# A change to a kernel

A Trainium2 kernel in raw Bass. Each change is traced through the code before it is run; then its result is given, and at the end why.

## The kernel

This version passes the check below. Parts that the changes do not touch are left out, as marked.

~~~python
import itertools
from collections import deque
from contextlib import ExitStack
import concourse.bass as bass
from concourse import mybir
F32 = mybir.dt.float32
F16 = mybir.dt.float16
BF16 = mybir.dt.bfloat16
I32 = mybir.dt.int32
I16 = mybir.dt.int16
U8 = mybir.dt.uint8
ALU = mybir.AluOpType
ACT = mybir.ActivationFunctionType
AX = mybir.AxisListType
P = 128
G = 512
KH = 4
H = 512
QUAD = 4
UNIT = 8
RING = 6
STAGE = 3
CVT = 3
SLOT = 2
GROUPS = 7
LANES = 2
LANE = 4
# ... lines 28 to 30 left out
ROWS = 4
ROW_SLOTS = 3
BANKS = 5
COUNT_BANKS = 3
# ... lines 35 to 53 left out
}
WEIGHTS = dict(sum=1, high=(3, 3, 4), low=(3, 3, 4))
STRIPS = dict(square=(34, 36), sum=(36, 38), high=(38, 41), low=(41, 44))
# ... lines 57 to 62 stand in the diff
        self.users, self.items, self.hidden = users, items, hidden
        self.low_seq = seq_len - P
        self.chunks = -(-items // P)
        self.pairs = self.chunks // 2
        self.groups = users // G
        self.blocks = users // P
        self.quads = G // QUAD
        self.units = G // UNIT
        self.width = next(n for n in range(512, 0, -1) if items % n == 0)
        self.strips = items // self.width
# ... lines 73 to 78 left out
    def quads_by(self, i, half=1):
# ... lines 80 to 82 left out
    def place_batches(self):
# ... lines 84 to 93 left out
        done = 0
        for batch in self.batches:
            while not free:
# ... lines 97 to 108 left out
                if r == self.rounds - 1:
                    late.append((done + 2, (self.group_of[b, 0], ("ret", b))))
                done += 1
# ... lines 112 to 115 left out
        assert self.mid_until > 0
def pooling_program(nc, pl, ids, ret_ids, emb, w_rec_t, b_rec, w_gate_t, b_gate, proj_t, proj_b,
                    emb_parts, pool_dram, ret_dram, out):
    NQ, NP, NG, NB, K = pl.chunks, pl.pairs, pl.groups, pl.blocks, pl.top_k
# ... lines 120 to 130 stand in the diff
        return 1 + max(n for n, step in enumerate(STEPS) if step[0] <= t)
    strip_steps = {"square": {9: 2}, "sum": {10: 2}, "high": {12: 2}, "low": {12: 2}}
    for t in range(3, TURNS):
        if t < NS:
            strip_steps["square"][begun(t - 1)] = t
            strip_steps["sum"][begun(t - 1) + 2] = t
        wide = len(LOADS[t - 1][1]) > 1
# ... lines 138 to 140 left out
    with ExitStack() as scope:
        def sem(name):
            return scope.enter_context(nc.semaphore(name))
        def sb(name, shape, dt):
            return scope.enter_context(nc.sbuf_tensor(name, shape, dt))
        counts = sb("counts", [P, 2 * NQ * G], U8)
        ring = sb("ring", [P, RING * 2 * 2 * H], F16)
        mid = sb("mid", [P, STAGE * 4096 + CVT * 2048], U8)
        keys = sb("keys", [P, 12288 + 2 * 8 * NQ * 2 * 2], U8)
        row_hots_t = sb("row_hots", [P, 2 * 8 * P * 2], F16)
        gathered = sb("gathered", [P, GROUPS * SLOT, H], F32)
# ... lines 152 to 165 left out
        fused_unscale = sb("fused_unscale", [P, NG], F32)
        weight_sq = sb("weight_sq", [P, 4], F32)
        strip_sq = sb("strip_sq", [P, NS], F32)
        strip_scale = sb("strip_scale", [P, NS], F32)
        strip_unscale = sb("strip_unscale", [P, NS], F32)
        out_scale = sb("out_scale", [P, 2, 2], F32)
        def part_of(tile, at, bytes_, dt):
            return tile[:, at:at + bytes_].bitcast(dt)
# ... lines 174 to 191 left out
        side = 2 * NQ * G // 2
# ... lines 193 to 224 left out
        SW = KH * W
# ... lines 226 to 230 left out
        bias_at = parts_at + 2 * 2 * SW * 2
        bias = part_of(counts, bias_at, 2 * W * 4, F32).rearrange("p (s w) -> p s w", s=2)
        strip_pairs = -(-(2 * SW * 4) // (2 * G))
        bias_pairs = -(-(bias_at + 2 * W * 4 - side) // (2 * G))
        slots_at = bias_at + 2 * W * 4
        slots_at += -slots_at % 64
        slots = [gathered[:, SLOT * a:SLOT * (a + 1)] for a in range(GROUPS)]
        slots.append(part_of(mid, 8192, 4096, F32).rearrange("p (a h) -> p a h", a=SLOT))
        slots += [part_of(counts, slots_at + 4096 * a, 4096, F32).rearrange("p (a h) -> p a h", a=SLOT) for a in range(3)]
        assert slots_at + 3 * 4096 <= 2 * NQ * G
        rows = ring[:, 0:ROW_SLOTS * ROWS * W * 2].bitcast(F32).rearrange("p (s v w) -> p s v w", s=ROW_SLOTS, v=ROWS)
# ... lines 242 to 247 stand in the diff
        dense_ps = [count_ps[:, 1], count_ps[:, 2]]
        def logit_bank(n):
# ... lines 250 to 287 left out
        raw_in = sem("raw_in")
        dense_made = sem("dense_made")
        dense_moved = sem("dense_moved")
# ... lines 291 to 308 left out
        fused_low = sem("fused_low")
# ... lines 310 to 313 left out
        strip_scaled = sem("strip_scaled")
        strip_high = sem("strip_high")
        strip_low = sem("strip_low")
# ... lines 317 to 323 stand in the diff
                eng.wait_ge(pooled_done, KH * (g + 1))
            else:
                eng.wait_ge(pair_pooled, g * (NP - 1) + i + 1)
# ... lines 327 to 355 left out
        def adds_in_last(i):
            first, last = ADDS_PASS[NG - 2:NG]
            return first + (last - first) * pass_work[i] // pass_work[-1]
        def adds_by_block(n):
            first, last = ADDS_PASS[NG - 1], len(pl.adds)
# ... lines 361 to 363 left out
        proj = proj_t.rearrange("(k p) i -> p k i", p=P)
        block0 = scope.enter_context(nc.Block())
        @block0.sync
        def _(sp):
            def load_ids(g):
                if g > 0:
                    sp.wait_ge(ids_ready, g)
                sp.dma_start(raw, ids[:, g]).then_inc(ids_in, 16)
            def load_stage(i):
                sp.dma_start(staged(i), table[:, 2 * i:2 * i + 2]).then_inc(staged_in(i)[0], 16)
            def store_parts(i):
                sp.wait_ge(low_made, i + 1)
                sp.dma_start(parts[:, 2 * i:2 * i + 2], ring_v[:, i % RING]).then_inc(ring_stored[i % RING], 16)
            def load_parts(p):
                i = p % NP
                wait_pair(sp, p - RING)
                if p - RING < NP:
                    sp.wait_ge(ring_stored[p % RING], 16 * ((p - RING) // RING + 1))
                sp.wait_ge(ring_stored[i % RING], 16 * (i // RING + 1))
                sp.dma_start(ring_v[:, p % RING], parts[:, 2 * i:2 * i + 2]).then_inc(ring_in[p % RING], 16)
            def store_pool(g):
                sp.wait_ge(pooled_moved, KH * (g + 1))
                sp.dma_start(pool_dram[g], pool_out).then_inc(pool_stored, 16)
            def load_pool(g):
                sp.wait_ge(pool_stored, 16 * (g + 1))
                if g > 0:
                    sp.wait_ge(fused_low, g)
                else:
                    sp.wait_ge(weight_low, 3)
                sp.dma_start(pool_t, pool_dram[g]).then_inc(pool_in, 16)
            def load_strip(t):
                c = LOADS[t][0]
                if t >= 2:
                    sp.wait_ge(strip_low, t - 1)
                sp.dma_start(strip[:, t % 2], proj[:, :, c * W:(c + 1) * W]).then_inc(strip_in[t % 2], 16)
            def load_bias(t):
                c = LOADS[t][0]
                if t >= 2:
# ... lines 402 to 407 stand in the diff
            sp.dma_start(b_gate_t[:], b_gate).then_inc(biases_in, 16)
            for n in range(NORM):
                if n >= 3:
                    sp.wait_ge(norm_squared, n - 2)
                if n == 8:
                    load_ids(1)
                sp.dma_start(norm_stage[:, n % 3], emb[:, n * NORM_CHUNKS * H:(n + 1) * NORM_CHUNKS * H])\
# ... lines 415 to 425 left out
            for g in range(1, NG):
                for i in range(NP):
# ... lines 428 to 432 left out
                    if g == NG - 2:
                        if i == 38:
                            sp.wait_ge(cvt_made, g * NP + 32)
                            sp.dma_start(raw_gate, w_gate_t.rearrange("(k p) n -> p k n", p=P)).then_inc(gate_in, 16)
                        if i == 46:
                            sp.wait_ge(cvt_made, g * NP + 40)
                            sp.dma_start(raw_rec, w_rec_t.rearrange("(k p) n -> p k n", p=P)).then_inc(rec_in, 16)
                    if g == NG - 1:
# ... lines 441 to 444 left out
                        if i == 34:
                            sp.wait_ge(cvt_made, (NG - 1) * NP + strip_pairs)
                            load_strip(0)
                            load_strip(1)
            sp.wait_ge(cvt_made, (NG - 1) * NP + bias_pairs)
            load_bias(0)
            store_pool(NG - 1)
            for t in range(TURNS):
                if t + 2 < TURNS:
                    load_strip(t + 2)
                if t == 4:
                    load_pool(2)
                if t == 20:
# ... lines 458 to 463 stand in the diff
            def column(block, n):
                return bass.IndirectOffsetOnAxis(ret_rows[:, block * K + n:block * K + n + 1], 0)
            def gather_batch(block, r):
                group = pl.group_of[block, r]
                event = pl.freed_by[block, r]
                if event is not None:
# ... lines 470 to 472 left out
                    elif kind == "cvt":
                        pool.wait_ge(cvt_made, NG * NP)
# ... lines 475 to 488 left out
            def gather_lane(block, turn):
                lane = block if block < LANES else 0
                for n in range(turn * LANE, min(turn * LANE + LANE, K)):
                    a = n % LANE
                    to, landed = gathered[:, lane * LANE + a], sum_in[lane][a]
                    if turn == 0:
                        pool.indirect_dma_start(to, None, source, column(block, n)).then_inc(landed, 16)
                    else:
                        pool.wait_ge(landed, lane_landed(block, a) - 16 * len(range(a, K, LANE)) + 16 * turn)
                        pool.indirect_dma_start(to, None, source, column(block, n), compute_op=ALU.add).then_inc(landed, 16)
# ... lines 499 to 517 left out
            def load_ret(g):
# ... lines 519 to 521 left out
                if g == 0:
                    pool.wait_ge(quad_counted, NG * pl.quads)
                else:
                    pool.wait_ge(gate_used, g)
                pool.dma_start(ret_raw, ret_dram[:, 4 * g:4 * g + 4]).then_inc(raw_in, 16)
            stored = SUMMED
            for index, (block, r) in enumerate(pl.batches):
# ... lines 529 to 551 left out
                if event is not None and event[0] == "add":
                    while stored < NB and event[1] > pl.last_add[stored]:
                        store_ret(stored)
                        stored += 1
                gather_batch(block, r)
            while stored < NB:
# ... lines 558 to 563 stand in the diff
                dve.drain()
                dve.wait_ge(ids_in, 16 * (g + 1))
                dve.scalar_tensor_tensor(asked_i, raw, 0.0, raw, ALU.is_lt, ALU.max)
                dve.drain()
                dve.tensor_scalar(item_i, asked_i, float(pl.items), -1.0, ALU.min, ALU.add)
# ... lines 569 to 579 left out
            def make_hots(n):
# ... lines 581 to 588 left out
                dve.tensor_tensor(chunk_hots[:, n % 2], cols[:, :, 0:NQ].broadcast_to((P, 8, NQ, 2)),
                                  ck.broadcast_to((P, 8, NQ, 2)), ALU.is_equal).then_inc(hots_made, 1)
            def split_low(i):
                dve.wait_ge(high_made, i + 1)
                dve.scalar_tensor_tensor(ring_v[:, i % RING, :, 1, :], staged(i), small[:, 1:2],
                                         ring_v[:, i % RING, :, 0, :], ALU.mult, ALU.subtract).then_inc(low_made, 1)
# ... lines 595 to 630 left out
            def users_over_rows(g):
                dve.wait_ge(dense_moved, 12 * g + 8)
                dve.drain()
                dve.tensor_tensor(user_t, user_t, ret_t, ALU.subtract)
            def mix(g, part):
                dve.drain()
                if part == 0:
                    dve.wait_ge(dense_moved, 12 * (g + 1))
                    dve.tensor_tensor(user_t, user_t, gate_t, ALU.mult)
                    dve.drain().then_inc(gate_used, 1)
                else:
                    dve.tensor_tensor(user_t, user_t, ret_t, ALU.add).then_inc(fused_made, 1)
# ... lines 643 to 648 left out
            def fused_part(g, part):
                return fused[g // 2][:, part, :, (g % 2) * G:(g % 2 + 1) * G]
            def low_fused(g):
                dve.wait_ge(fused_high, g + 1)
                dve.scalar_tensor_tensor(fused_part(g, 1), user_t, fused_scale[:, g:g + 1], fused_part(g, 0),
                                         ALU.mult, ALU.subtract).then_inc(fused_low, 1)
            def scale_strip(c):
                dve.wait_ge(strip_summed, c + 1)
                dve.drain()
                scale_from_squares(dve, spare_ps[:, c % 2:c % 2 + 1], expo[:], strip_scale[:, c:c + 1],
                                   strip_unscale[:, c:c + 1])
                dve.drain().then_inc(strip_scaled, 1)
            def low_strip(t):
                c = LOADS[t][0]
                dve.wait_ge(strip_high, t + 1)
                dve.scalar_tensor_tensor(strip_parts[:, t % 2, 1], strip[:, t % 2], strip_scale[:, c:c + 1],
                                         strip_parts[:, t % 2, 0], ALU.mult, ALU.subtract).then_inc(strip_low, 1)
            def scale_out(t, first, last):
                c, at = LOADS[t][0], first - LOADS[t][1][0]
# ... lines 668 to 673 stand in the diff
                    dve.drain()
                    scale_from_squares(dve, spare_ps[:, 8 + w:9 + w], expo[:], weight_scale[:, w:w + 1],
                                       weight_unscale[:, w:w + 1])
                dve.drain()
                dve.tensor_scalar(user_unscale, weight_unscale[:, 0:1], small[:, 2:3], None, ALU.mult)
                dve.drain().then_inc(weight_scaled, 1)
            def low_weight(w):
                scale = weight_scale[:, 0:1] if w == 0 else weight_scale[:, 1:2]
                dve.wait_ge(weight_high, w + 1)
                dve.scalar_tensor_tensor(weight_parts[w][:, 1], weight_raws[w], scale, weight_parts[w][:, 0],
                                         ALU.mult, ALU.subtract).then_inc(weight_low, 1)
            def low_pool(g):
                dve.wait_ge(pool_high, g + 1)
                dve.scalar_tensor_tensor(pool_parts[:, 1], pool_t, small[:, 1:2], pool_parts[:, 0],
                                         ALU.mult, ALU.subtract).then_inc(pool_low, 1)
# ... lines 689 to 696 left out
            def low_both(g, part):
                if part == 0:
                    dve.wait_ge(both_high, 2 * g + 1)
                    dve.scalar_tensor_tensor(user_parts[:, 1], user_t, both_scale[:, g:g + 1], user_parts[:, 0],
                                             ALU.mult, ALU.subtract).then_inc(both_low, 1)
                else:
                    dve.wait_ge(both_high, 2 * g + 2)
                    for half in range(2):
                        at = slice(half * KH // 2, (half + 1) * KH // 2)
                        dve.scalar_tensor_tensor(ret_low[half], ret_t[:, at], both_scale[:, g:g + 1], ret_high[:, at],
                                                 ALU.mult, ALU.subtract).then_inc(both_low, 1)
# ... lines 708 to 773 left out
            for g in range(NG):
# ... lines 775 to 778 left out
                made = 2
# ... lines 780 to 820 left out
            for n, (t, g, b) in enumerate(STEPS):
                r, v = divmod(n, ROWS)
                if v == 0 and r >= ROW_SLOTS:
                    dve.wait_ge(rows_stored[r % ROW_SLOTS], 16 * (r // ROW_SLOTS))
                if n == begun(t):
                    dve.wait_ge(bias_in[t % 2], 16 * (t // 2 + 1))
                one = out_scale[:, t % 2, g - LOADS[t][1][0]:g - LOADS[t][1][0] + 1]
                first, both = logit_bank(n - 1), bias[:, t % 2:t % 2 + 1].broadcast_to((P, 2, W))
                if v % 2 == 1 and first + 1 < BANKS:
                    dve.wait_ge(logits_made, n + 1)
                    dve.scalar_tensor_tensor(rows[:, r % ROW_SLOTS, v - 1:v + 1], banks_ps[:, first:first + 2, 0:W],
                                             one, both, ALU.mult, ALU.add).then_inc(logits_moved, 2)
                elif v % 2 == 1:
                    for m in (n - 1, n):
                        dve.wait_ge(logits_made, m + 1)
                        dve.scalar_tensor_tensor(rows[:, r % ROW_SLOTS, m % ROWS], banks_ps[:, logit_bank(m), 0:W],
                                                 one, bias[:, t % 2], ALU.mult, ALU.add).then_inc(logits_moved, 1)
                if n in strip_steps["sum"]:
                    scale_strip(strip_steps["sum"][n])
                if n in strip_steps["low"]:
# ... lines 841 to 848 stand in the diff
                    scale_out(0, 1, 2)
                    scale_out(1, 1, 2)
                    dve.drain()
                if n == LOGITS[3]["flow"]:
                    for made in range(NS, TURNS):
                        if low_at[made] <= n < ended(made) and 3 in LOADS[made][1]:
                            scale_out(made, 3, 4)
# ... lines 856 to 861 stand in the diff
                g, k = divmod(q, pl.quads)
                act.wait_ge(quad_counted, q + 1)
                act.activation(counts_v[:, g % 2, :, k * QUAD:(k + 1) * QUAD],
                               count_ps[:, q % COUNT_BANKS, 0:QUAD * NQ].rearrange("p (u c) -> p c u", u=QUAD),
                               ACT.Copy).then_inc(quad_moved, 1)
# ... lines 867 to 877 left out
            def widen(p):
# ... lines 879 to 883 left out
                act.activation(cvt[:, p % CVT], counts_v[:, g % 2, 2 * i:2 * i + 2], ACT.Copy).then_inc(cvt_made, 1)
            def square_weight(w):
                act.wait_ge((rec_in, gate_in, gate_in)[w], 16)
                act.wait_ge(cvt_made, (NG - 2) * NP + 8)
# ... lines 888 to 891 left out
            def high_weight(w):
# ... lines 893 to 895 left out
                scale = weight_scale[:, 0:1] if w == 0 else weight_scale[:, 1:2]
# ... lines 897 to 935 left out
            def high_fused(g):
# ... lines 937 to 943 left out
                act.activation(fused[g // 2][:, 0, :, (g % 2) * G:(g % 2 + 1) * G], user_t, ACT.Copy,
                               scale=fused_scale[:, g:g + 1]).then_inc(fused_high, 1)
# ... lines 946 to 964 left out
            def square_strip(c):
                act.wait_ge(strip_in[c % 2], 16 * (c // 2 + 1))
                if c > 2:
                    act.wait_ge(logits_made, ended(c - 2))
# ... lines 969 to 971 left out
            def high_strip(t):
                c = LOADS[t][0]
                act.wait_ge(strip_in[t % 2], 16 * (t // 2 + 1))
                act.wait_ge(strip_scaled, c + 1)
                if t >= 2:
                    act.wait_ge(logits_made, ended(t - 2))
                act.activation(strip_parts[:, t % 2, 0], strip[:, t % 2], ACT.Copy, scale=strip_scale[:, c:c + 1])\
                    .then_inc(strip_high, 1)
            def store_rows(r):
                t, g, b = STEPS[r * ROWS]
                c = LOADS[t][0]
                first = g * GROUP_BLOCKS
# ... lines 984 to 993 stand in the diff
            for q in range(pl.quads):
                move_quad(q)
                if q % 7 == 6 and squared < NORM:
# ... lines 997 to 1004 left out
            for g in range(NG):
                moved = 0
                for i in range(NP):
# ... lines 1008 to 1023 left out
                    else:
                        dense_step(i, PASS)
                        for c in range(2):
                            if STRIPS["square"][c] == i:
                                square_strip(c)
                            if STRIPS["high"][c] == i:
                                act.wait_ge(cvt_made, NP * (NG - 1) + strip_pairs + strip_pairs)
                                high_strip(c)
            for n in range(LAST):
                if n in strip_steps["square"]:
                    square_strip(strip_steps["square"][n])
                dense_step(n, LOGITS)
                if n in strip_steps["high"]:
# ... lines 1037 to 1047 stand in the diff
                pe.wait_ge(ids_ready, g + 1)
                if g > 0:
                    pe.wait_ge(recip_made, g)
                asked = present[:].rearrange("p (k t v) -> p k t v", t=2, v=2)
                for part in range(2):
                    last = pe.matmul(spare_ps.rearrange("p (k v) -> p k v", v=2), ones_h[:], asked[:, :, part, :],
                                     start=(part == 0), stop=(part == 1))
                last.then_inc(present_counted, 1)
            def count_quad(q):
# ... lines 1057 to 1059 left out
                slot = q // 2 % 2
                for u in range(QUAD):
                    pair, v = divmod(q % 2 * QUAD + u, 2)
                    to = count_ps[:, q % COUNT_BANKS, u * NQ:(u + 1) * NQ]
                    for part in range(2):
                        last = pe.matmul(to, row_hots[:, slot, pair * 2 + part, :, v],
                                         chunk_hots[:, slot, pair * 2 + part, :, v],
                                         start=(part == 0), stop=(part == 1))
                last.then_inc(quad_counted, 1)
            def pool_half(g, i, half):
# ... lines 1070 to 1076 left out
                for m in range(half * KH // 2, (half + 1) * KH // 2):
                    if i == 0 and g > 0:
                        pe.wait_ge(pooled_moved, KH * (g - 1) + m + 1)
                    for c in range(2):
                        for part in range(2):
                            last = pe.matmul(pooled_ps[:, m], ring_v[:, p % RING, c, part, m * P:(m + 1) * P],
# ... lines 1083 to 1088 left out
            def split_products(to, weights, high, low, m, first, last):
                for k in range(KH):
                    for at, (w, x) in enumerate(((0, high[k]), (0, low[k]), (1, high[k]))):
                        done = pe.matmul(to, weights[:, w, k, m * P:(m + 1) * P], x,
                                         start=(first and k == 0 and at == 0), stop=(last and k == KH - 1 and at == 2))
                return done
            def dense_piece(g, s):
                z = 12 * g + s
                kind, m = ORDER[g][s]
                to = dense_ps[s % 2]
                if z >= 2:
                    pe.wait_ge(dense_moved, z - 1)
                if kind == USER:
# ... lines 1102 to 1104 left out
                    last = split_products(to, w_rec, high, low, m, True, True)
                elif kind == TURN:
                    pe.wait_ge(raw_in, 16 * (g + 1))
                    for b in range(4):
                        last = pe.transpose(to[:, b * P:(b + 1) * P], ret_raw[:, b, m * P:(m + 1) * P], identity[:])
                else:
# ... lines 1111 to 1114 left out
                    last = split_products(to, w_gate[:, :, KH:2 * KH], high, low, m, False, True)
# ... lines 1116 to 1162 left out
            def make_logits(n):
# ... lines 1164 to 1170 left out
                if n >= BANKS:
                    pe.wait_ge(logits_moved, n - BANKS + 1)
                at_user = (g % 2 * GROUP_BLOCKS + b) * P
                for k in range(KH):
                    for at, (f, w) in enumerate(((0, 0), (0, 1), (1, 0))):
                        last = pe.matmul(banks_ps[:, logit_bank(n), 0:W], fused[g // 2][:, f, k, at_user:at_user + P],
                                         strip_parts[:, t % 2, w, k, :],
                                         start=(k == 0 and at == 0), stop=(k == KH - 1 and at == 2))
                last.then_inc(logits_made, 1)
# ... lines 1180 to 1187 left out
            for g in range(NG):
                counted = 0
                for i in range(NP):
# ... lines 1191 to 1194 left out
                    for half in range(2):
                        while g + 1 < NG and counted < pl.quads_by(i, half):
                            count_quad((g + 1) * pl.quads + counted)
                            counted += 1
                        pool_half(g, i, half)
                    if g == NG - 1:
# ... lines 1201 to 1203 left out
                                sum_strip(c)
            for n in range(LAST):
                make_logits(n)
# ... lines 1207 to 1212 stand in the diff
    dve.tensor_scalar(expo, expo, float(EXP_BIAS + 2), None, ALU.add)
    dve.drain()
    dve.tensor_scalar(expo, expo, 1, None, ALU.logical_shift_right)
    dve.drain()
    dve.tensor_scalar(expo, expo, -1.0, float(2 * EXP_BIAS + F16_TOP + 1), ALU.mult, ALU.add)
# ... lines 1218 to 1220 left out
    dve.tensor_scalar(scale.bitcast(I32), expo, 23, None, ALU.logical_shift_left)
    dve.drain()
    dve.tensor_scalar(expo, expo, -1.0, float(2 * EXP_BIAS), ALU.mult, ALU.add)
    dve.drain()
    dve.tensor_scalar(unscale.bitcast(I32), expo, 23, None, ALU.logical_shift_left)
def kernel(r_sequence_ids, r_retrieved_indices, L0_rec_item_embeddings, L0_rec_W_rec, L0_rec_b_rec,
# ... lines 1227 to 1233 left out
    users, seq_len = seq.shape
    pl = Plan(seq_len, ret.shape[1], users, items, hidden)
# ... lines 1236 to 1260 left out
~~~

## The check

Each version is built for the chip and then run in the instruction-level simulator with its race detector on. The run must end, and the outputs must be finite and agree with the reference within bounds. A version can fail by a data race, a semaphore race, a deadlock, NaN or inf, wrong values, a read of memory that it has not written, or a refusal by the build. The simulator fills memory that was never written with NaN and refuses most reads of bytes that still belong to an earlier tile. The race detector takes semaphore waits and drains, with what follows from them, as order. Queue order serves between TensorE's matmuls and transposes, except in the row-tile case below; on another engine it does not order a compute instruction's write after an earlier compute instruction's read, whatever the distance. It also counts as data races, when nothing orders them, two engines on one PSUM bank and 32-partition quadrant, reads included; two matmuls from different row tiles of one tiling mode into one bank and quadrant; and two Pool instructions in which different Q7 cores both read or both write the same 16 partitions, the cores being counted from each operand's start partition. A wait on an engine's compute instruction covers its earlier compute instructions. Most reads of SBUF or PSUM bytes last written under another tensor's name are refused, padding included.

## Change 1, to the kernel above

~~~diff
--- before.py
+++ after.py
@@ -57,6 +57,8 @@
 ADDS_PASS = (0, 28, 56, 114)
 ADDS_END = 225
 ALONE = 17
+USERS_AT, USERS_STEPS = 270, 12
+SUMS_AT = (296, 320)
 class Plan:
     def __init__(self, seq_len, top_k, users, items, hidden):
         self.seq_len, self.top_k = seq_len, top_k
@@ -120,11 +122,14 @@
     NS, W = pl.strips, pl.width
     GROUP_BLOCKS = G // P
     LOADS = [(c, (0, 1)) for c in range(NS)] + [(c, (2,)) for c in range(ALONE)]
-    LOADS += [(c, (2, 3)) for c in range(ALONE, NS)] + [(c, (3,)) for c in range(ALONE)]
+    LOADS += [(c, (3,)) for c in range(ALONE)]
     TURNS = len(LOADS)
     STEPS = [(t, g, b) for g in range(2) for t in range(2) for b in range(GROUP_BLOCKS)]
     STEPS += [(t, g, b) for t in range(2, TURNS) for g in LOADS[t][1] for b in range(GROUP_BLOCKS)]
     LAST = len(STEPS)
+    PAIRS = (NS - ALONE) // 2
+    FOURS = 4 * PAIRS
+    B11, B21, B22, T1, T2, T4, T3 = range(7)
     def begun(t):
         return min(n for n, step in enumerate(STEPS) if step[0] == t)
     def ended(t):
@@ -242,6 +247,22 @@
         fused = [part_of(area, 0, 2 * KH * 2 * G * 2, F16).rearrange("p (t k u) -> p t k u", t=2, k=KH)
                  for area in (keys, mid)]
         banks_ps = scope.enter_context(nc.psum_tensor("banks_ps", [P, KH + COUNT_BANKS + 1, 512], F32))
+        pair_raw = part_of(counts, 0, 2 * SW * 4, F32).rearrange("p (s k w) -> p s k w", s=2, k=KH)
+        pair_parts = [part_of(area, at, 7 * SW * 2, F16).rearrange("p (i t k w) -> p i t k w", i=7, t=2, k=2)
+                      for area, at in ((gathered[:].rearrange("p a h -> p (a h)").bitcast(U8), 0), (counts, 2 * SW * 4))]
+        pair_sums = part_of(counts, slots_at, 3 * SW * 2, F32).rearrange("p (i k w) -> p i k w", i=3, k=2)
+        pair_bias = row_hots_t[:].bitcast(F32)[:, 0:4 * W].rearrange("p (z s w) -> p z s w", z=2, s=2)
+        whole = part_of(counts, 2 * SW * 4, 8192, F32).rearrange("p (k u) -> p k u", k=KH)
+        user_sums = part_of(counts, 2 * SW * 4 + 8192, 8192, F32).rearrange("p (i k u) -> p i k u", i=4, k=2)
+        sum_parts = part_of(keys, 0, 16384, F16).rearrange("p (g t i k u) -> p g t i k u", g=2, t=2, i=4, k=2)
+        bias_step = part_of(counts, 44032, W * 4, F32)
+        first_out, fifth_out, first_sum, second_up, third_up, fourth_sum, second_sum, third_sum = [
+            part_of(counts, side + W * 4 * i, W * 4, F32) for i in range(8)]
+        pair_few = part_of(keys, 16384, 160, F32)
+        pair_scale = pair_few[:, 0:2 * PAIRS].rearrange("p (n f) -> p n f", f=2)
+        pair_unscale = pair_few[:, 2 * PAIRS:3 * PAIRS]
+        four_scale = pair_few[:, 3 * PAIRS:5 * PAIRS].rearrange("p (n g) -> p n g", g=2)
+        assert 2 * SW * 4 + 7 * SW * 2 <= 44032 and 44032 + W * 4 <= side
         pooled_ps = banks_ps[:, 0:KH]
         count_ps = banks_ps[:, KH:KH + COUNT_BANKS]
         spare_ps = banks_ps[:, KH + COUNT_BANKS]
@@ -317,7 +338,37 @@
         logits_made = sem("logits_made")
         logits_moved = sem("logits_moved")
         rows_stored = [sem(f"rows_stored{s}") for s in range(ROW_SLOTS)]
-        last_stored = sem("last_stored")
+        pair_raw_in = sem("pair_raw_in")
+        pair_bias_in = [sem(f"pair_bias_in{s}") for s in range(2)]
+        pair_scaled = sem("pair_scaled")
+        pair_summed = sem("pair_summed")
+        pair_high = sem("pair_high")
+        pair_low = sem("pair_low")
+        users_summed = sem("users_summed")
+        users_high = sem("users_high")
+        users_low = sem("users_low")
+        p1_made, p2_made, p3_made, p4_made, p5_made, p6_made, p7_made = [sem(f"p{i}_made") for i in range(1, 8)]
+        first_moved = sem("first_moved")
+        fifth_moved = sem("fifth_moved")
+        first_summed = sem("first_summed")
+        second_raised = sem("second_raised")
+        third_raised = sem("third_raised")
+        fourth_summed = sem("fourth_summed")
+        second_summed = sem("second_summed")
+        third_summed = sem("third_summed")
+        def pair_source(i):
+            if i in (B11, B21, B22):
+                return pair_raw[:, i // B22, (0, 2, 2)[i]:(2, 4, 4)[i]]
+            return pair_raw[:, 1, 0:2] if i == T3 else pair_sums[:, i - T1]
+        def pair_factor(p, i):
+            plain = 1 if i in (B11, B21, T4) else 0
+            return pair_scale[:, p, plain:plain + 1]
+        def four_of(q):
+            return q // 4, 2 + q % 4 // 2, q % 2
+        def product_bank(i):
+            return banks_ps[:, i - 1, 0:W]
+        def four_moved(q, n):
+            return LAST + 4 * q + n
         def wait_pair(eng, p):
             g, i = divmod(p, NP)
             if i == NP - 1:
@@ -402,6 +453,22 @@
                     sp.wait_ge(logits_moved, ended(t - 2))
                 sp.dma_start(bias[:, t % 2], proj_b.rearrange("(a n) -> a n", a=1)[:, c * W:(c + 1) * W]
                              .broadcast_to((P, W))).then_inc(bias_in[t % 2], 16)
+            def load_pair(p):
+                if p == 0:
+                    sp.wait_ge(dense_made, 12 * NG)
+                    sp.wait_ge(fused_low, NG)
+                else:
+                    sp.wait_ge(pair_low, 7 * p)
+                for s in range(2):
+                    c = ALONE + 2 * p + s
+                    sp.dma_start(pair_raw[:, s], proj[:, :, c * W:(c + 1) * W]).then_inc(pair_raw_in, 16)
+            def load_pair_bias(p):
+                c = ALONE + 2 * p
+                if p >= 2:
+                    sp.wait_ge(logits_moved, four_moved(4 * (p - 1), 0))
+                sp.dma_start(pair_bias[:, p % 2].rearrange("p s w -> p (s w)"),
+                             proj_b.rearrange("(a n) -> a n", a=1)[:, c * W:(c + 2) * W].broadcast_to((P, 2 * W)))\
+                    .then_inc(pair_bias_in[p % 2], 16)
             load_ids(0)
             sp.dma_start(ret_rows[:], ret_ids).then_inc(ret_ids_in, 16)
             sp.dma_start(b_rec_t[:], b_rec).then_inc(biases_in, 16)
@@ -458,6 +525,15 @@
                     load_pool(3)
                 if t + 1 < TURNS:
                     load_bias(t + 1)
+                if t == NS + ALONE + 4:
+                    load_pair(0)
+                    load_pair_bias(0)
+                    load_pair_bias(1)
+                if t == NS + ALONE + 12:
+                    load_pair(1)
+            for p in range(2, PAIRS):
+                load_pair(p)
+                load_pair_bias(p)
         @block0.gpsimd
         def _(pool):
             source = emb.rearrange("p (c h) -> (p c) h", h=H)
@@ -558,6 +634,29 @@
                 store_ret(stored)
                 stored += 1
             load_ret(3)
+            for q in range(FOURS):
+                p, g, j = four_of(q)
+                if q % 4 == 0:
+                    pool.wait_ge(pair_bias_in[p % 2], 16 * (p // 2 + 1))
+                    pool.drain()
+                    pool.tensor_tensor(bias_step, pair_bias[:, p % 2, 1], pair_bias[:, p % 2, 0], ALU.subtract)
+                    pool.drain()
+                pool.wait_ge(first_moved, q + 1)
+                if q > 0:
+                    pool.wait_ge(logits_moved, four_moved(q - 1, 1))
+                pool.tensor_tensor(first_sum, first_out, pair_bias[:, p % 2, 0], ALU.add).then_inc(first_summed, 1)
+                pool.wait_ge(second_summed, q + 1)
+                pool.drain()
+                pool.tensor_tensor(second_up, second_sum, bias_step, ALU.add).then_inc(second_raised, 1)
+                pool.wait_ge(third_summed, q + 1)
+                if q > 0:
+                    pool.wait_ge(logits_moved, four_moved(q - 1, 2))
+                pool.tensor_tensor(third_up, third_sum, bias_step, ALU.add).then_inc(third_raised, 1)
+                pool.wait_ge(fifth_moved, q + 1)
+                if q > 0:
+                    pool.wait_ge(logits_moved, four_moved(q - 1, 4))
+                pool.drain()
+                pool.tensor_tensor(fourth_sum, second_up, fifth_out, ALU.add).then_inc(fourth_summed, 1)
         @block0.vector
         def _(dve):
             def prepare_ids(g):
@@ -668,6 +767,67 @@
                 dve.drain()
                 dve.tensor_scalar(out_scale[:, t % 2, at:at + last - first], fused_unscale[:, first:last],
                                   strip_unscale[:, c:c + 1], None, ALU.mult)
+            def scale_pairs():
+                scales = strip_scale[:, ALONE:NS].rearrange("p (n s) -> p n s", s=2)
+                unscales = strip_unscale[:, ALONE:NS].rearrange("p (n s) -> p n s", s=2)
+                dve.wait_ge(dense_made, 12 * NG)
+                dve.drain()
+                dve.tensor_tensor(pair_scale[:, :, 0], scales[:, :, 0], scales[:, :, 1], ALU.min)
+                dve.tensor_tensor(pair_unscale, unscales[:, :, 0], unscales[:, :, 1], ALU.max)
+                dve.drain()
+                dve.tensor_scalar(pair_scale[:, :, 1], pair_scale[:, :, 0], 1.0 / 16, None, ALU.mult)
+                for g in (2, 3):
+                    dve.tensor_scalar(four_scale[:, :, g - 2], pair_unscale, fused_unscale[:, g:g + 1], 16.0, ALU.mult, ALU.mult)
+                dve.drain()
+                dve.tensor_scalar(pair_scale[:, :, 0], pair_scale[:, :, 0], 0.25, None, ALU.mult)
+                dve.drain().then_inc(pair_scaled, 1)
+            def join_users(g):
+                dve.drain()
+                dve.tensor_tensor(whole, fused_part(g, 0), fused_part(g, 1), ALU.add)
+            def sum_users(g, i):
+                half = G // 2
+                dve.drain()
+                if i == 1:
+                    dve.tensor_tensor(user_sums[:, 0], whole[:, 0:2, half:], whole[:, 2:4, half:], ALU.add)
+                elif i == 2:
+                    dve.tensor_tensor(user_sums[:, 1], user_sums[:, 0], whole[:, 0:2, :half], ALU.subtract)
+                elif i == 3:
+                    dve.tensor_tensor(user_sums[:, 2], whole[:, 0:2, :half], whole[:, 0:2, half:], ALU.subtract)
+                else:
+                    dve.tensor_tensor(user_sums[:, 3], whole[:, 2:4, :half], user_sums[:, 1], ALU.subtract)
+                    dve.drain().then_inc(users_summed, 1)
+            def low_users(g):
+                dve.wait_ge(users_high, g - 1)
+                dve.scalar_tensor_tensor(sum_parts[:, g - 2, 1], user_sums, 0.25, sum_parts[:, g - 2, 0],
+                                         ALU.mult, ALU.subtract).then_inc(users_low, 1)
+            def sum_pair(p, i):
+                b11, b21, b12, b22 = [pair_raw[:, s, k:k + 2] for s in range(2) for k in (0, 2)]
+                dve.drain()
+                if i == 0:
+                    if p == 0:
+                        dve.wait_ge(raw_in, 16 * NG)
+                    dve.wait_ge(pair_raw_in, 32 * (p + 1))
+                    done = dve.tensor_tensor(pair_sums[:, 0], b12, b11, ALU.subtract)
+                elif i == 1:
+                    done = dve.tensor_tensor(pair_sums[:, 1], b22, pair_sums[:, 0], ALU.subtract)
+                elif i == 2:
+                    done = dve.tensor_tensor(pair_sums[:, 2], b21, pair_sums[:, 1], ALU.subtract)
+                else:
+                    done = dve.tensor_tensor(b12, b22, b12, ALU.subtract)
+                done.then_inc(pair_summed, 1)
+            def low_pair(p, i):
+                dve.wait_ge(pair_high, 7 * p + i + 1)
+                dve.scalar_tensor_tensor(pair_parts[p % 2][:, i, 1], pair_source(i), pair_factor(p, i),
+                                         pair_parts[p % 2][:, i, 0], ALU.mult, ALU.subtract).then_inc(pair_low, 1)
+            def prepare_pair(p, quarter, at):
+                if p is None:
+                    return
+                if quarter == 0:
+                    sum_pair(p, at)
+                elif quarter == 2:
+                    low_pair(p, at)
+                elif quarter == 3 and at < 3:
+                    low_pair(p, 4 + at)
             def scale_weights():
                 dve.wait_ge(weight_summed, 1)
                 for w in range(2):
@@ -841,8 +1001,9 @@
                     made = strip_steps["low"][n]
                     low_strip(made)
                     ready = [group for group in LOADS[made][1] if group == 0 or LOGITS[group]["flow"] < n]
-                    scale_out(made, ready[0], ready[-1] + 1)
-                    dve.drain()
+                    if ready:
+                        scale_out(made, ready[0], ready[-1] + 1)
+                        dve.drain()
                 dense_scales(n, LOGITS)
                 dense_parts(n, LOGITS)
                 if n == LOGITS[1]["flow"]:
@@ -856,6 +1017,56 @@
                     dve.drain()
                 for k in range(adds_by_block(n - 1), adds_by_block(n)):
                     add_batch(k)
+                if n == USERS_AT:
+                    scale_pairs()
+                for g in (2, 3):
+                    at = n - USERS_AT - USERS_STEPS * (g - 2)
+                    if at == 0:
+                        join_users(g)
+                    if 1 <= at <= 4:
+                        sum_users(g, at)
+                    if at == 8:
+                        low_users(g)
+                for p in range(2):
+                    at = n - SUMS_AT[p]
+                    if 0 <= at < 4:
+                        sum_pair(p, at)
+                    if 6 <= at < 13:
+                        low_pair(p, at - 6)
+            for q in range(FOURS):
+                p, g, j = four_of(q)
+                r = LAST // ROWS + q
+                slot, one = rows[:, r % ROW_SLOTS], four_scale[:, p, g - 2:g - 1]
+                ahead = p + 1 if 1 <= p < PAIRS - 1 else None
+                dve.wait_ge(p6_made, q + 1)
+                dve.wait_ge(first_summed, q + 1)
+                if q > 0:
+                    dve.wait_ge(second_raised, q)
+                dve.scalar_tensor_tensor(second_sum, product_bank(6), one, first_sum, ALU.mult, ALU.add)\
+                    .then_inc(second_summed, 1)
+                prepare_pair(ahead, q % 4, 0)
+                dve.wait_ge(rows_stored[r % ROW_SLOTS], 16 * (r // ROW_SLOTS))
+                dve.wait_ge(p2_made, q + 1)
+                dve.scalar_tensor_tensor(slot[:, 0], product_bank(2), one, first_sum, ALU.mult, ALU.add)\
+                    .then_inc(logits_moved, 1)
+                dve.wait_ge(p7_made, q + 1)
+                if q > 0:
+                    dve.wait_ge(third_raised, q)
+                dve.drain()
+                dve.scalar_tensor_tensor(third_sum, product_bank(7), one, second_sum, ALU.mult, ALU.add)\
+                    .then_inc(third_summed, 1)
+                prepare_pair(ahead, q % 4, 1)
+                dve.wait_ge(p5_made, q + 1)
+                dve.wait_ge(third_raised, q + 1)
+                dve.scalar_tensor_tensor(slot[:, 3], product_bank(5), one, third_up, ALU.mult, ALU.add).then_inc(logits_moved, 1)
+                prepare_pair(ahead, q % 4, 2)
+                dve.wait_ge(p4_made, q + 1)
+                dve.scalar_tensor_tensor(slot[:, 2], product_bank(4), one, third_sum, ALU.mult, ALU.add).then_inc(logits_moved, 1)
+                prepare_pair(ahead, q % 4, 3)
+                dve.wait_ge(p3_made, q + 1)
+                dve.wait_ge(fourth_summed, q + 1)
+                dve.scalar_tensor_tensor(slot[:, 1], product_bank(3), one, fourth_sum, ALU.mult, ALU.add)\
+                    .then_inc(logits_moved, 1)
         @block0.scalar
         def _(act):
             def move_quad(q):
@@ -984,10 +1195,32 @@
                 act.wait_ge(logits_moved, ROWS * (r + 1))
                 act.dma_start(out.rearrange("(b p) i -> p b i", p=P)[:, first:first + ROWS, c * W:(c + 1) * W],
                              rows[:, r % ROW_SLOTS]).then_inc(rows_stored[r % ROW_SLOTS], 16)
-            def store_last_rows(v):
-                act.wait_ge(logits_moved, LAST - ROWS + v + 1)
-                act.dma_start(out.rearrange("(b p) i -> p b i", p=P)[:, pl.blocks - ROWS + v, (ALONE - 1) * W:ALONE * W],
-                             rows[:, (LAST // ROWS - 1) % ROW_SLOTS, v]).then_inc(last_stored, 16)
+            def high_users(g):
+                act.wait_ge(users_summed, g - 1)
+                act.wait_ge(logits_made, 2 * GROUP_BLOCKS * NS)
+                act.activation(sum_parts[:, g - 2, 0], user_sums, ACT.Copy, scale=0.25).then_inc(users_high, 1)
+            def high_pair(p, i):
+                act.wait_ge(pair_scaled, 1)
+                if i in (B11, B21, B22):
+                    act.wait_ge(pair_raw_in, 32 * (p + 1))
+                else:
+                    act.wait_ge(pair_summed, 4 * p + i - T1 + 1)
+                if p == 0:
+                    act.wait_ge(raw_in, 16 * NG)
+                elif p == 1:
+                    act.wait_ge(users_low, 2)
+                else:
+                    act.wait_ge(p3_made, 4 * (p - 1))
+                act.activation(pair_parts[p % 2][:, i, 0], pair_source(i), ACT.Copy, scale=pair_factor(p, i))\
+                    .then_inc(pair_high, 1)
+            def store_four(q):
+                p, g, j = four_of(q)
+                c, r = ALONE + 2 * p, LAST // ROWS + q
+                at = g * GROUP_BLOCKS + j
+                act.wait_ge(logits_moved, four_moved(q, 4))
+                act.dma_start(out.rearrange("(b p) i -> p b i", p=P)[:, at:at + 3:2, c * W:(c + 2) * W],
+                             rows[:, r % ROW_SLOTS].rearrange("p (b s) w -> p b (s w)", b=2))\
+                    .then_inc(rows_stored[r % ROW_SLOTS], 16)
             act.wait_ge(columns_made, 1)
             act.activation(norm[:, 0:1], ones_f[:, 0:1], ACT.Sigmoid)
             squared = 0
@@ -1037,11 +1270,36 @@
                     high_strip(strip_steps["high"][n])
                 if n >= ROWS + 2 and n % ROWS == 2:
                     store_rows(n // ROWS - 1)
-            for v in range(ROWS):
-                store_last_rows(v)
-            act.wait_ge(last_stored, 16 * ROWS)
+                for g in (2, 3):
+                    if n == USERS_AT + USERS_STEPS * (g - 2) + 6:
+                        high_users(g)
+                for p in range(2):
+                    if 4 <= n - SUMS_AT[p] < 11:
+                        high_pair(p, n - SUMS_AT[p] - 4)
+            for q in range(FOURS):
+                p, g, j = four_of(q)
+                one = four_scale[:, p, g - 2:g - 1]
+                act.wait_ge(p1_made, q + 1)
+                if q == 0:
+                    act.wait_ge(strip_low, TURNS)
+                    act.wait_ge(pair_scaled, 1)
+                else:
+                    act.wait_ge(first_summed, q)
+                act.activation(first_out, product_bank(1), ACT.Copy, scale=one).then_inc(first_moved, 1)
+                if q == 0:
+                    store_rows(LAST // ROWS - 1)
+                else:
+                    store_four(q - 1)
+                act.wait_ge(p5_made, q + 1)
+                if q > 0:
+                    act.wait_ge(fourth_summed, q)
+                act.activation(fifth_out, product_bank(5), ACT.Copy, scale=one).then_inc(fifth_moved, 1)
+                if 1 <= p < PAIRS - 1 and q % 4 > 0:
+                    for i in ((0, 1), (2, 3, 4), (5, 6))[q % 4 - 1]:
+                        high_pair(p + 1, i)
+            store_four(FOURS - 1)
             for s in range(ROW_SLOTS):
-                act.wait_ge(rows_stored[s], 16 * len(range(s, LAST // ROWS - 1, ROW_SLOTS)))
+                act.wait_ge(rows_stored[s], 16 * len(range(s, LAST // ROWS + FOURS, ROW_SLOTS)))
         @block0.tensor
         def _(pe):
             def count_present(g):
@@ -1207,6 +1465,48 @@
                 if n in strip_steps["sum"]:
                     sum_strip(strip_steps["sum"][n])
                 dense_step(n, LOGITS)
+            def product(to, users, strips, made):
+                for k in range(2):
+                    for f, w in ((0, 0), (0, 1), (1, 0)):
+                        last = pe.matmul(to, users[:, f, k], strips[:, w, k], start=(k == 0 and f == 0 and w == 0),
+                                         stop=(k == 1 and f == 1))
+                last.then_inc(made, 1)
+            def users_of(q, row, column):
+                p, g, j = four_of(q)
+                at = g % 2 * G + (j + 2 * row) * P
+                return fused[g // 2][:, :, 2 * column:2 * column + 2, at:at + P]
+            def sums_of(q, i):
+                p, g, j = four_of(q)
+                return sum_parts[:, g - 2, :, i - 1, :, j * P:(j + 1) * P]
+            for q in range(FOURS):
+                strips = pair_parts[q // 4 % 2]
+                if q == 0:
+                    pe.wait_ge(logits_moved, LAST)
+                    pe.wait_ge(users_low, 2)
+                    pe.wait_ge(dense_moved, 12 * NG)
+                else:
+                    pe.wait_ge(first_moved, q)
+                pe.wait_ge(pair_low, 7 * (q // 4 + 1))
+                product(product_bank(1), users_of(q, 0, 0), strips[:, B11], p1_made)
+                if q > 0:
+                    pe.wait_ge(second_summed, q)
+                product(product_bank(6), sums_of(q, 2), strips[:, T2], p6_made)
+                if q > 0:
+                    pe.wait_ge(logits_moved, four_moved(q - 1, 1))
+                product(product_bank(2), users_of(q, 0, 1), strips[:, B21], p2_made)
+                if q > 0:
+                    pe.wait_ge(third_summed, q)
+                product(product_bank(7), sums_of(q, 3), strips[:, T3], p7_made)
+                if q > 0:
+                    pe.wait_ge(fifth_moved, q)
+                    pe.wait_ge(logits_moved, four_moved(q - 1, 2))
+                product(product_bank(5), sums_of(q, 1), strips[:, T1], p5_made)
+                if q > 0:
+                    pe.wait_ge(logits_moved, four_moved(q - 1, 3))
+                product(product_bank(4), users_of(q, 1, 1), strips[:, T4], p4_made)
+                if q > 0:
+                    pe.wait_ge(logits_moved, four_moved(q - 1, 4))
+                product(product_bank(3), sums_of(q, 4), strips[:, B22], p3_made)
 def scale_from_squares(dve, squares, expo, scale, unscale):
     dve.tensor_scalar(expo, squares.bitcast(I32), 23, None, ALU.logical_shift_right)
     dve.drain()
~~~

### Trace

1. Hunks in order.
- Constants `USERS_AT, USERS_STEPS = 270, 12` and `SUMS_AT = (296, 320)`.
- `LOADS` loses the (2,3) turns; `PAIRS`, `FOURS` and `B11..T3` are added.
- New views: `pair_raw`, `pair_parts`, `pair_sums`, `whole`, `user_sums`, `bias_step`, `first_out..third_sum` in `counts`/`gathered`; `sum_parts`, `pair_few` in `keys`; `pair_bias` in `row_hots_t`.
- `last_stored` is removed; new semaphores and helpers; `product_bank(i)` is bank i-1.
- SP: `load_pair`, `load_pair_bias` and their calls.
- Pool: a q loop of four adds plus `bias_step`.
- DVE: scales, user sums, pair sums, low parts, an `if ready` guard, and a q loop reading banks 1 to 6.
- ACT: `high_users`, `high_pair`, `store_four`, and a q loop reading banks 0 and 4.
- PE: seven products per q.

2. Sizes. `pair_few` has 160 bytes = 40 floats, so 5·PAIRS ≤ 40 and PAIRS ≤ 8. The input shapes are left out. The constants fit NS = 25, W = 400, PAIRS = 4, FOURS = 16, TURNS = 59. STEPS then has 16 + 23·8 + 34·4 = 336 = LAST. With SW = 1600, the assert needs 12800 + 22400 = 35200 ≤ 44032 and 45632 ≤ side; NQ = 98 gives side = 50176. `SUMS_AT[1] + 12 = 332 < 336`. This reading is an inference from the constants, and the semaphore steps below do not depend on it.

3. PSUM banks per q. PE writes P1→0, P6→5, P2→1, P7→6, P5→4, P4→3, P3→2.
- Bank 0: ACT reads after `p1_made`; PE rewrites after `first_moved >= q`.
- Bank 5: DVE reads after `p6_made`; PE waits for `second_summed >= q`.
- Banks 1, 3, 2: DVE increments `logits_moved` in the order slot 0, 3, 2, 1, giving counts 1, 2, 3, 4. PE waits for `four_moved(q-1, 1)`, `(q-1, 3)` and `(q-1, 4)`, which match banks 1, 3 and 2.
- Bank 6: `third_summed >= q` guards the rewrite.
- At q = 0, `pe.wait_ge(logits_moved, LAST)` and `dense_moved >= 12*NG` free the old users.

4. Bank 4 has two readers in the same q. Are they ordered?
- ACT: `act.wait_ge(p5_made, q + 1)`, `act.wait_ge(fourth_summed, q)` for q > 0, then `act.activation(fifth_out, product_bank(5), ...)`, incrementing `fifth_moved`.
- DVE: `dve.wait_ge(p5_made, q + 1)`, `dve.wait_ge(third_raised, q + 1)`, then `dve.scalar_tensor_tensor(slot[:, 3], product_bank(5), one, third_up, ...)`.
Both read `banks_ps[:, 4, 0:W]` on all 128 partitions.

5. Does the ACT read come before the DVE read through some chain? The DVE has no wait on `fifth_moved`. Its waits up to this point in trip q are `p6_made`, `first_summed`, `second_raised >= q`, `rows_stored`, `p2_made`, `p7_made`, `third_raised` and `p5_made`.
- `third_raised >= q+1` comes from Pool's `third_up` add. In Pool's program `pool.wait_ge(fifth_moved, q + 1)` stands after that add, so the chain carries only `fifth_moved >= q`, from the previous trip.
- `p5_made >= q+1`: PE waited for `fifth_moved >= q`, again the previous trip.
- `first_summed >= q+1` carries `first_moved >= q+1`, the ACT read of bank 0, which precedes the fifth read.
- `rows_stored[r % 3] >= 16*(r//3)` is the store of row group r-3, issued earlier by ACT.
- `prepare_pair`: `ahead` is None for p = 0, so q = 0 to 3 add no waits.
At q = 0 nothing places the ACT read first.

6. Does the DVE read come before the ACT read? At q = 0 ACT waits for `p1_made >= 1`, `strip_low`, `pair_scaled`, then `logits_moved >= LAST` inside `store_rows(LAST//ROWS - 1)`, then `p5_made >= 1`. The DVE read of bank 4 is `logits_moved` = LAST + 2 = 338, and ACT waits only for 336. For q > 0, `store_four(q-1)` waits for `four_moved(q-1, 4)` = LAST + 4q, which is below LAST + 4q + 2. P5 on PE waited for `four_moved(q-1, 2)` only. Neither direction is ordered. The Trainium skill, "PSUM — Partial Sum Buffer", states that two engines on one bank and quadrant collide, read against read included, and the check counts that pair as a data race. The pair is unordered on every trip, from q = 0 on.

7. Do the Pool instructions race among themselves or with other engines? All operands span 128 partitions from partition 0, so each Q7 core keeps its own 16 partitions. `bias_step` is framed by drains. `first_sum` waits for `four_moved(q-1, 1)`, which covers both DVE reads. `second_up` is written after `pool.drain()` and read after another drain. `third_up` waits for `four_moved(q-1, 2)`, and `fourth_sum` waits for `four_moved(q-1, 4)`. No Pool operand lies in PSUM, so the operands are legal.

8. DVE neighbours. `second_sum` is rewritten after `second_raised >= q`, and the drain before the `third_sum` instruction orders its read. `third_sum` is read for slot 2 after `third_raised >= q+1`, which follows its write. Its rewrite at q+1 follows a drain. Each instruction takes one PSUM tensor input only.

9. `pair_raw_in` is shared by two DMAs in flight. Its waits are for 32·(p+1), the full count, and load p waits for `pair_low >= 7p`, which follows the earlier waits through `pair_high`. The counts agree. `pair_bias_in` has one semaphore per slot, and its reload waits for `four_moved(4(p-1), 0)`, the end of pair p-2.

10. Deadlock in the main loop. SP at t = NS+ALONE+4 = 46 waits for `dense_made >= 48` and `fused_low >= 4`; turns from 42 on already need group 3. At t = 54 `load_pair(1)` waits for `pair_low >= 7`, made by DVE step 308. `begun(54)` = 268 + 48 = 316. Before that wait SP has issued strip 56 and bias 55, and bias 55 waits for `ended(53)` = 316, so 308 is already passed. `sum_pair(1, 0)` at step 320 finds the load issued. No cycle shows in the printed lines.

11. Aliasing. `pair_parts[1]` overlaps `whole` and `user_sums`; `high_pair` for p = 1 waits for `users_low >= 2`. `sum_parts` overwrites `fused[0]` after `logits_made >= 8·NS`. `first_out` overlays the strip area after `strip_low >= TURNS`. The other views in `counts`, `keys` and `gathered` (lines 174 to 230) are left out, so their overlap with `whole` and `pair_raw` cannot be traced here.

12. Values. P1 = A11·B11, P2 = A12·B21, P6 = S2·T2, P7 = S3·T3, P5 = S1·T1, P4 = A22·T4 with T4 = B21 − T2, P3 = S4·B22. With these definitions C11 = P1+P2, C12 = P1+P6+P5+P3, C21 = P1+P6+P7+P4, C22 = P1+P6+P7+P5 depend on the naming. `sum_users` forms S1 = A21+A22, S2 = S1−A11, S3 = A11−A21, S4 = A12−S2, which is the Winograd form. Scales: plain users meet 1/16, quartered sums meet 1/4, and both are undone by 16. The bias needs a look: slot 3 (C22) uses `third_up` with bias 1, slot 2 (C21) bias 0, slot 1 (C12) bias 1 through `second_up`. The layout `(b s)` matches the store.

13. Weighing. The build, the counts and the arithmetic show no fault in the printed lines. The unordered ACT and DVE reads of bank 4 in steps 4 to 6 exist on every schedule and are met at q = 0, before any output comparison. The forecast is a data race, a PSUM bank conflict on `product_bank(5)`.

Verdict before the run: it fails with a data race (chance of passing: 6 in 100).

### Result

The version failed with a data race.

~~~text
PsumBankConflict: PSUM bank conflict (core 0): DVE READ(banks_ps) and the earlier Activation READ(banks_ps) both use PSUM bank 4, partitions 0-31, and nothing orders them: the earlier instruction is Activation instruction #1040 and engine DVE is only synchronized with Activation instructions through #1038.
Prior Instruction I-10551 : ACT Activation wait:S[p5_made]>=1 out=[dt.float32@counts_set+13044:[[25088, 128], [1, 500]]] in=[dt.float32@banks_ps_set+2048:[[4096, 128], [1, 500]], 0, dt.float32@keys_set+4108:[[4640, 128], [1, 1]], 0] func=ActivationFunctionType.Copy  update:S[fifth_moved]++1
Current Instruction I-7838 : DVE TensorScalarPtr wait:S[third_raised]>=1 out=[dt.float32@ring_set+1500:[[6144, 128], [1, 500]]] in=[dt.float32@banks_ps_set+2048:[[4096, 128], [1, 500]], dt.float32@keys_set+4108:[[4640, 128], [1, 1]], dt.float32@counts_set+14544:[[25088, 128], [1, 500]]] op0=AluOpType.mult reverse0=False op1=AluOpType.add reverse1=False apply_transpose=False is_tensor_scalar_addr=False is_scalar_tensor_tensor=True is_tensor_tensor_scan=False negate_second_output=False  update:S[logits_moved]++1
~~~

## Trying a fix

Steps 4 to 6 found this: the message's bank 4 is `product_bank(5)`, Activation #1040 is the `fifth_out` read, and DVE, synchronized only through #1038, reads it for `slot[:, 3]`. DVE must wait for the current trip's `fifth_moved`. No other product bank has two readers.

~~~diff
--- before.py
+++ after.py
@@ -1059,4 +1059,5 @@
                 dve.wait_ge(p5_made, q + 1)
                 dve.wait_ge(third_raised, q + 1)
+                dve.wait_ge(fifth_moved, q + 1)
                 dve.scalar_tensor_tensor(slot[:, 3], product_bank(5), one, third_up, ALU.mult, ALU.add).then_inc(logits_moved, 1)
                 prepare_pair(ahead, q % 4, 2)
~~~

`fifth_moved >= q + 1` puts the ACT read before the DVE read, and PE's waits before the next P5 cover both. The ACT read needs only `p5_made` of this trip and DVE results of earlier trips; the `high_pair` calls stand after it, so no wait cycle arises. The printed Pool and DVE buffers also look ordered. The main risk is a later fault on a view whose lines are left out. Chance of passing: 84 in 100.

The patched version passed the check.

The pass confirms that this trip's `fifth_moved`, waited for before the DVE read, cures the race; the patched version was not run on a chip. It gives up the overlap of the two reads of bank 4. At q = 7 and q = 11 the added wait orders nothing new. The forecast's "needs only `p5_made` of this trip and DVE results of earlier trips" is false: ACT also waits for this trip's `p1_made` and for Pool's `fourth_summed >= q`.

## Why change 1 failed

The rule that decides the case comes from the check and from the Trainium skill, "PSUM — Partial Sum Buffer": two engines may not use one bank and quadrant at once, even when both only read. A wait of each reader on the matmul orders both after the write, and neither against the other. Before the change, the printed lines that read a `logit_bank` were the DVE's alone.

A chip would be harmed when the reads overlap: that page reports a `PSUM_COLLISION` error and mostly wrong data for colliding readers on trn2.

The trace in hindsight. Steps 4 to 6 decided it. Step 6's "The pair is unordered on every trip" is false: at q = 7 and q = 11, `prepare_pair(ahead, q % 4, 1)` calls `low_pair(p + 1, 5)` before the DVE read, and its wait on `pair_high` is met by `high_pair(p + 1, 5)`, which ACT issues after that trip's `fifth_out` read.

Step 2 guessed the shapes, and "W = 400" is false: the message's access patterns show 500 columns, so W = 500. Its "SW = 1600" and "12800 + 22400 = 35200 ≤ 44032 and 45632 ≤ side" are false with it: SW = 2000, 16000 + 28000 = 44000 ≤ 44032, and 46032 ≤ 50176. The side value holds: `fifth_out` at float offset 13044 is byte 52176 = 50176 + 2000.

Step 2's "the semaphore steps below do not depend on it" is false for the numbers: the counts 336 and 338 and step 10 rest on the guessed NS = 25, which the message bears out without printing it: the `counts` row of 25088 floats gives NQ = 98, and the only multiple of 500 that makes 98 chunks is 12500 items, or 25 strips. Step 11 left aliasing open; the patched version adds one wait and passes, so the check finds nothing there.

To carry over. When a change lets ScalarE and VectorE both use one PSUM bank and quadrant, check that a wait, direct or through a chain, puts one access after the other's completion in the same trip; a shared wait on the matmul's semaphore orders neither against the other.
